# A change to a kernel

A Trainium2 kernel in Tile for eight cores. Each change is traced through the code before it is run; then its result is given, and at the end why.

## The inputs

From the reference program:

~~~python
kernel_name = 'mk_conv_attn_hybrid_d2_conv_nchw384_r2_3d1904'
~~~

The reference program's inputs, by name, type and shape, before any split over the cores:

~~~text
x: bfloat16 [16, 192, 32, 32]
L0_conv_ln_g: bfloat16 [192, 32, 32]
L0_conv_ln_b: bfloat16 [192, 32, 32]
L0_conv_wq_p: bfloat16 [8, 24, 24]
L0_conv_bq_p: bfloat16 [8, 24]
L0_conv_wq_d: bfloat16 [192, 1, 3, 3]
L0_conv_bq_d: bfloat16 [192]
L0_conv_wk_p: bfloat16 [8, 24, 24]
L0_conv_bk_p: bfloat16 [8, 24]
L0_conv_wk_d: bfloat16 [192, 1, 3, 3]
L0_conv_bk_d: bfloat16 [192]
L0_conv_wv_p: bfloat16 [8, 24, 24]
L0_conv_bv_p: bfloat16 [8, 24]
L0_conv_wv_d: bfloat16 [192, 1, 3, 3]
L0_conv_bv_d: bfloat16 [192]
L0_conv_alpha: bfloat16 [8]
L0_conv_w_f: bfloat16 [192, 192]
L0_conv_b_f: bfloat16 [192]
L1_attn_W_qkv: bfloat16 [576, 192]
L1_attn_W_proj: bfloat16 [192, 192]
L1_attn_b_proj: bfloat16 [192]
L1_ffn_gate_w: bfloat16 [192, 4]
L1_ffn_gate_b: bfloat16 [4]
L1_ffn_w1: bfloat16 [4, 192, 768]
L1_ffn_b1: bfloat16 [4, 768]
L1_ffn_w2: bfloat16 [4, 768, 192]
L1_ffn_b2: bfloat16 [4, 192]
~~~

## The kernel

This version passes the check below. Parts that the changes do not touch are left out, as marked.

~~~python
import numpy as np
import ml_dtypes
import concourse.bass as bass
import concourse.tile as tile
from concourse import mybir
from concourse.libnrt import PhysicalAddress
from concourse.kernels.custom_comms.operand import get_peer_info
F32 = mybir.dt.float32
BF = mybir.dt.bfloat16
ACT = mybir.ActivationFunctionType
OP = mybir.AluOpType
AX = mybir.AxisListType
NI = 2
THRESH = 6143.5
SC = 32 ** -0.5
ALL = ("core_a", "core_b", "hbm")
def input_shard_spec():
    return {"x": (ALL, None, None, None)}
def logical_to_pa(arm, rank):
    want = arm.logical - arm.logical % 8 + rank
    for pnc in range(8):
        pa = PhysicalAddress(arm.pa.node_id, arm.pa.rid, pnc)
        if pa.to_logical() == want:
            return pa
    raise AssertionError("rank not on this chip")
def kernel(tc, ins, outs):
    nc = tc.nc
    ins = {k: v[tuple(slice(None) for _ in v.shape)] for k, v in ins.items()}
    out = outs[0][:, :, :, :]
    V = nc.vector
    S = nc.scalar
    G = nc.gpsimd
    PE = nc.tensor
    pid = nc.sync.partition_id()
    scratch = nc.dram_tensor("gather_scratch", [16, 192, 1024], BF)
# ... lines 36 to 42 left out
    with st:
        const = st.enter_context(tc.sbuf_pool(name="const", bufs=1))
        work = st.enter_context(tc.sbuf_pool(name="work", bufs=2))
        small = st.enter_context(tc.sbuf_pool(name="small", bufs=2))
        st2 = ExitStack()
        persist = st.enter_context(tc.sbuf_pool(name="persist", bufs=1))
        xs1p = st.enter_context(tc.sbuf_pool(name="xs1p", bufs=1))
        setup = st2.enter_context(tc.sbuf_pool(name="setup", bufs=1))
        st.enter_context(tc.manual_schedule(engines={mybir.EngineType.PE, mybir.EngineType.Activation, mybir.EngineType.SP, mybir.EngineType.Pool}))
        ps = st.enter_context(tc.psum_pool(name="ps", bufs=4))
        ps2 = st.enter_context(tc.psum_pool(name="ps2", bufs=2))
        def pa(shape, dt=F32):
            t = ps.tile([128, 512], F32, tag="a", name="pa")
            return t
        xin = ins["x"]
        def cview(t):
            return t.rearrange("(k j p) a b -> k p j (a b)", j=4, k=2)
        eps = const.tile([128, 1], F32, name="eps")
        V.memset(eps[:], 1e-5)
        S.preload_act_table_set("natural_log_exp_and_others")
        xraw = [setup.tile([96, 2, 1024], BF, name=f"xraw{b}") for b in range(NI)]
        gsb = setup.tile([96, 2, 1024], BF, name="gsb")
        bsb = setup.tile([96, 2, 1024], BF, name="bsb")
        natw = setup.tile([96, 3, 2, 25], BF, name="natw")
        wdn = setup.tile([96, 3, 2, 9], BF, name="wdn")
        bdn = setup.tile([96, 3, 2], BF, name="bdn")
# ... lines 69 to 78 left out
        wqn = setup.tile([96, 6, 192], BF, name="wqn")
        nc.sync.dma_start(out=wqn[:], in_=ins["L1_attn_W_qkv"].rearrange("(h f) c -> f h c", f=96))
        wpn = setup.tile([96, 2, 192], BF, name="wpn")
        nc.sync.dma_start(out=wpn[:], in_=ins["L1_attn_W_proj"].rearrange("(j p) f -> p j f", p=96))
        wfn = setup.tile([96, 2, 8, 32], BF, name="wfn")
# ... lines 84 to 86 left out
        bpj = setup.tile([96, 2], BF, name="bpj")
        nc.sync.dma_start(out=bpj[:], in_=ins["L1_attn_b_proj"].rearrange("(j p) -> p j", p=96))
        bpr = setup.tile([97, 192], BF, name="bpr")
        nc.sync.dma_start(out=bpr[96:97, :], in_=ins["L1_attn_b_proj"].unsqueeze(0))
        alf = setup.tile([128, 8], BF, name="alf")
        nc.sync.dma_start(out=alf[:], in_=ins["L0_conv_alpha"].partition_broadcast(128))
        resw = const.tile([97, 2, 96], BF, name="resw")
# ... lines 94 to 96 left out
        ident = const.tile([128, 128], BF, name="ident")
        G.memset(ident[:], 1.0)
        G.affine_select(out=ident[:], in_=ident[:], pattern=[[-1, 128]], compare_op=OP.is_equal, fill=0.0, base=0, channel_multiplier=1)
        avg = const.tile([96, 96], F32, name="avg")
        V.memset(avg[:], 1.0 / 96.0)
        wqk = const.tile([128, 8, 3, 64], BF, name="wqk")
        wv = const.tile([128, 8, 3, 32], BF, name="wv")
        G.memset(wqk[:].bitcast(F32), 0.0)
        G.memset(wv[:].bitcast(F32), 0.0)
        wA = setup.tile([96, 3, 2, 9, 32], BF, name="wA")
# ... lines 107 to 109 left out
        for b in range(NI):
            xs.append((xs1p if b else setup).tile([128, 8, 34 * 32], BF, name=f"xs{b}"))
            xc.append(persist.tile([100, 2, 1024], BF, name=f"xc{b}"))
# ... lines 113 to 118 left out
        def image_ln_gen(b):
            st6 = small.tile([96, 4, 6], F32, name="st6")
            for k in range(4):
                V.bn_stats(out=st6[:, k, :], in_=xraw[b][:, k // 2, (k % 2) * 512:(k % 2) * 512 + 512])
            mv = small.tile([96, 2], F32, name="mv")
            V.bn_aggr(out=mv[:], in_=st6[:])
            me = small.tile([96, 2], F32, name="me")
            V.tensor_copy(me[:, 0:1], mv[:, 0:1])
            V.scalar_tensor_tensor(out=me[:, 1:2], in0=mv[:, 0:1], scalar=mv[:, 0:1], in1=mv[:, 1:2], op0=OP.mult, op1=OP.add)
            p = pa(None)
            PE.matmul(p[0:96, 0:2], lhsT=avg[:], rhs=me[:], start=True, stop=True)
            mg = small.tile([96, 2], F32, name="mg")
            V.tensor_copy(mg[:], p[0:96, 0:2])
            var = small.tile([96, 1], F32, name="var")
            V.scalar_tensor_tensor(out=var[:], in0=mg[:, 0:1], scalar=mg[:, 0:1], in1=mg[:, 1:2], op0=OP.mult, op1=OP.subtract)
            rs = small.tile([96, 1], F32, name="rs")
            S.activation(var[:], var[:], ACT.Ln, scale=-1.0, bias=eps[0:96])
            S.activation(rs[:], var[:], ACT.Exp, scale=-0.5)
            nm = small.tile([96, 1], F32, name="nm")
# ... lines 138 to 158 left out
        for w in (2, 0, 1):
# ... lines 160 to 162 left out
            p = ps.tile([128, 1024], BF, tag="a", name="p")
# ... lines 164 to 172 left out
        bmask = const.tile([128, 4, 32], F32, name="bmask")
# ... lines 174 to 177 left out
        ral = const.tile([128, 2], F32, name="ral")
        for j in range(4):
            V.reciprocal(ral[32 * j:32 * j + 32, :], alf[32 * j:32 * j + 32].rearrange("p (k j) -> p j k", j=4)[:, j])
        w1 = const.tile([97, 2, 4, 768], BF, name="w1")
# ... lines 182 to 184 left out
        w2 = const.tile([128, 4, 6, 192], BF, name="w2")
        nc.sync.dma_start(out=w2[:], in_=ins["L1_ffn_w2"].rearrange("e (k p) d -> p e k d", p=128))
        gw = const.tile([97, 2, 4], BF, name="gw")
        nc.sync.dma_start(out=gw[0:96], in_=ins["L1_ffn_gate_w"].rearrange("(j p) e -> p j e", p=96))
        nc.sync.dma_start(out=gw[96:97, 0], in_=ins["L1_ffn_gate_b"].unsqueeze(0))
        b2r = persist.tile([32, 192], BF, name="b2r")
        nc.sync.dma_start(out=b2r[:], in_=ins["L1_ffn_b2"].unsqueeze(0).to_broadcast([8, 4, 192]))
        b2b = const.tile([32, 8, 192], BF, name="b2b")
        G.affine_select(out=b2b[:], in_=b2r[:].unsqueeze(1).to_broadcast([32, 8, 192]), pattern=[[-4, 8], [0, 192]], compare_op=OP.is_ge, fill=0.0, base=0, channel_multiplier=1)
        G.affine_select(out=b2b[:], in_=b2b[:], pattern=[[4, 8], [0, 192]], compare_op=OP.is_ge, fill=0.0, base=3, channel_multiplier=-1)
        wfT = const.tile([128, 2, 192], BF, name="wfT")
        wT = const.tile([96, 2, 3, 6, 32], BF, name="wT")
        w2T = const.tile([97, 2, 192], BF, name="w2T")
        def weight_prep():
            for k in range(2):
                p = ps.tile([128, 1024], BF, tag="a", name="p")
# ... lines 201 to 204 left out
            for ch in range(2):
                p = ps.tile([128, 1024], BF, tag="a", name="p")
# ... lines 207 to 211 left out
            wpT = setup.tile([96, 2, 192], BF, name="wpT")
            p = ps.tile([128, 1024], BF, tag="a", name="p")
# ... lines 214 to 217 left out
            yield
            p = pa(None)
            for f in range(2):
                for m in range(2):
                    PE.matmul(p[0:96, f * 192:f * 192 + 192], lhsT=wpn[:, m, f * 96:f * 96 + 96], rhs=wpT[:, m, :], start=(m == 0), stop=(m == 1), skip_group_check=True)
            S.copy(w2T[0:96], p[0:96, 0:384].rearrange("p (m c) -> p m c", m=2))
            p = pa(None)
            for m in range(2):
                PE.matmul(p[96:97, 0:192], lhsT=bpj[:, m:m + 1], rhs=wpT[:, m, :], start=(m == 0), stop=(m == 1), skip_group_check=True)
            V.tensor_tensor(out=w2T[96:97, 0, :], in0=p[96:97, 0:192], in1=bpr[96:97, :], op=OP.add)
            yield
        RS = [const.tile([128, 8, 6], F32, name=f"rs{b}") for b in range(NI)]
        ones = const.tile([128, 1], F32, name="ones")
        V.memset(ones[:], 1.0)
        GE = [mybir.EngineType.PE, mybir.EngineType.Activation, mybir.EngineType.DVE, mybir.EngineType.Pool, mybir.EngineType.SP]
        osb = const.tile([96, NI, 2, 1024], BF, name="osb")
# ... lines 234 to 236 left out
        TT = [None, None]
        QKV = [None, None]
        AN = [None, None]
        UT = [work.tile([97, 2, 1024], BF, name=f"uT{b}", bufs=1) for b in range(NI)]
        AT = work.tile([97, 2, 1024], BF, name="aT", bufs=1)
        VA = [work.tile([128, 8, 6, 33], BF, name=f"va{b}", bufs=1) for b in range(NI)]
# ... lines 243 to 246 left out
        GATE = [None, None]
        def conv_gen(b):
            qk = work.tile([128, 8, 512], BF, name="qk", bufs=1)
            vs = work.tile([128, 2, 1024], BF, name="vs", bufs=2)
            conv[b] = (qk, vs)
            def v_part():
                for k in range(2):
                    for half in range(2):
                        p = pa(None)
                        for dy in range(3):
                            c = (16 * half + dy) * 32
                            for i in range(4):
                                PE.matmul(p[32 * i:32 * i + 32, :], lhsT=wv[:, 4 * k + i, dy, :], rhs=xs[b][:, 4 * k + i, c:c + 512],
                                          start=(dy == 0), stop=(dy == 2), skip_group_check=True)
                        (S.copy if half and not b else V.tensor_copy)(vs[:, k, half * 512:half * 512 + 512], p[:, :])
                        yield
            def qk_part():
                for tt in range(8):
                    p = pa(None)
                    for h in range(8):
                        ov = p[:, :].rearrange("p (w h d) -> p h w d", w=2, h=8)[:, h]
# ... lines 268 to 271 left out
                        if h == 3:
                            yield
                    (S.copy if tt % 2 and not b else V.tensor_copy)(qk[:, tt, :], p[:, :])
                    yield
            parts = (v_part, qk_part) if b == 0 else (qk_part, v_part)
            for part in parts:
                yield from part()
        def chan_attn_gen(b):
            qk, vs = conv[b]
            pl = pa(None)
            for k in range(2):
                for tt in range(8):
                    PE.matmul(pl[:, k * 128:k * 128 + 128], lhsT=qk[:, tt, 256 + k * 128:384 + k * 128], rhs=qk[:, tt, k * 128:k * 128 + 128],
                              start=(k == 0 and tt == 0), stop=(tt == 7), skip_group_check=True)
            lg = small.tile([128, 2, 128], F32, name="lg", bufs=1)
            for k in range(2):
                V.scalar_tensor_tensor(out=lg[:, k, :], in0=pl[:, k * 128:k * 128 + 128], scalar=ral[:, k:k + 1], in1=bmask[:].rearrange("p j d -> p (j d)"), op0=OP.mult, op1=OP.add)
            mx = small.tile([128, 2], F32, name="mx")
            V.tensor_reduce(out=mx[:], in_=lg[:], axis=AX.X, op=OP.max)
            V.tensor_scalar(out=mx[:], in0=mx[:], scalar1=-1.0, scalar2=None, op0=OP.mult)
            sm = small.tile([128, 2], F32, name="sm")
# ... lines 293 to 295 left out
            at = small.tile([128, 2, 128], BF, name="at", bufs=1)
            V.tensor_tensor(out=at[:], in0=lg[:], in1=sm[:].unsqueeze(2).to_broadcast([128, 2, 128]), op=OP.mult)
            yield
            p = ps.tile([128, 1024], BF, tag="a", name="p")
            for k in range(2):
                PE.transpose(p[:, k * 128:k * 128 + 128], at[:, k, :], ident[:])
            abd = small.tile([128, 2, 128], BF, name="abd", bufs=1)
            V.tensor_copy(abd[:], p[:, 0:256].rearrange("p (k c) -> p k c", k=2))
            yield
            pm = pa(None)
            for k in range(2):
                PE.matmul(pm[:, k * 192:k * 192 + 192], lhsT=abd[:, k, :], rhs=wfT[:, k, :], start=(k == 0), stop=True, skip_group_check=True)
            mt = small.tile([128, 2, 192], BF, name="mt")
            V.tensor_copy(mt[:], pm[:, 0:384].rearrange("p (k c) -> p k c", k=2))
            yield
            t1 = work.tile([128, 8, 192], F32, name="t1", bufs=2)
            t1s[b] = t1
            for tp in range(4):
                p = pa(None)
                for u in range(2):
                    c = (2 * tp + u) * 128
                    for k in range(2):
                        PE.matmul(p[:, u * 192 + k * 96:u * 192 + k * 96 + 96], lhsT=xc[b][0:97, k, c:c + 128], rhs=resw[:, k, :],
                                  start=(u == 0 and k == 0), stop=False, skip_group_check=True)
                    for k in range(2):
                        PE.matmul(p[:, u * 192:u * 192 + 192], lhsT=vs[:, k, c:c + 128], rhs=mt[:, k, :], start=False, stop=(k == 1), skip_group_check=True)
                (V.tensor_copy if b else S.copy)(t1[:, 2 * tp:2 * tp + 2, :], p[:, 0:384].rearrange("p (t c) -> p t c", t=2))
                yield
        def token_ln_gen(src, dst, split):
            tn = work.tile([128, 8, 192], BF, name="tn", bufs=1)
            for half in range(2):
                h0 = 4 * half
                s6 = small.tile([128, 4, 6], F32, name="s6")
                m2 = small.tile([128, 4, 2], F32, name="m2")
# ... lines 330 to 332 left out
                r8 = small.tile([128, 4], F32, name="r8")
                S.activation(r8[:], m2[:, :, 1], ACT.Ln, bias=eps[:])
                S.activation(r8[:], r8[:], ACT.Exp, scale=-0.5)
                n8 = small.tile([128, 4], F32, name="n8")
# ... lines 337 to 344 left out
        def to_channels(tn, dst, halves=(0, 1)):
            for half in halves:
                pp = ps.tile([128, 1024], BF, tag="a", name="p")
                for q in range(4):
                    for ch in range(2):
                        PE.transpose(pp[0:96, ch * 512 + q * 128:ch * 512 + q * 128 + 128], tn[:, half * 4 + q, ch * 96:ch * 96 + 96], ident[:])
                V.tensor_copy(dst[0:96, :, half * 512:half * 512 + 512], pp[0:96, :].rearrange("p (c t) -> p c t", c=2))
                yield
        def qkv_gen(b):
            tT = work.tile([97, 2, 1024], BF, name="tT", bufs=1)
            yield from token_ln_gen(t1s[b], tT, b == 0)
            qT = work.tile([128, 2, 1024], BF, name="qT", bufs=2)
            kT = work.tile([128, 2, 1024], BF, name="kT", bufs=2)
            va = VA[b]
            an = work.tile([128, 8, 192], BF, name=f"an{b}", bufs=1)
            AN[b] = an
            QKV[b] = (qT, kT, va)
            for g in range(2):
                for half in range(2):
                    for w, dst in ((0, kT), (1, qT)):
                        n = 128 if g == 0 else 64
                        p = pa(None)
                        for ch in range(2):
                            PE.matmul(p[0:n, :], lhsT=wT[:, ch, w, 4 * g:4 * g + n // 32, :], rhs=tT[0:96, ch, half * 512:half * 512 + 512], start=(ch == 0), stop=(ch == 1))
                        (S.copy if w and not b else V.tensor_copy)(dst[0:n, g, half * 512:half * 512 + 512], p[0:n, :])
                        yield
            for tp in range(4):
                p = pa(None)
                for u in range(2):
                    tt = 2 * tp + u
# ... lines 375 to 377 left out
                yield
        off = [sum(1024 - 128 * z for z in range(kt)) for kt in range(9)]
        PT = {}
        late = []
        def score_gen(b, pr):
            qT, kT, va = QKV[b]
            if not late:
                st2.close()
                late.append(st.enter_context(tc.sbuf_pool(name="late", bufs=1, reuse_waits="tile")))
            pT = late[0].tile([128, 2, off[8]], BF, name="pT", bufs=2)
            PT[b, pr] = pT
            for kt in range(8):
                L = 1024 - 128 * kt
                for q0 in range(0, L, 512):
                    n = min(512, L - q0)
                    p2 = ps2.tile([128, 2, 512], F32, tag="s", name="p2")
                    for u in range(2):
                        h = 2 * pr + u
                        g, i = h // 4, h % 4
                        PE.matmul(p2[:, u, 0:n], lhsT=kT[32 * i:32 * i + 32, g, kt * 128:kt * 128 + 128],
                                  rhs=qT[32 * i:32 * i + 32, g, kt * 128 + q0:kt * 128 + q0 + n], start=True, stop=True)
                    S.activation(pT[:, :, off[kt] + q0:off[kt] + q0 + n], p2[:, :, 0:n], ACT.Exp, scale=SC)
                    if q0 == 0:
                        dg = pT[:, :, off[kt]:off[kt] + 128]
                        G.affine_select(out=dg, in_=dg, pattern=[[0, 2], [1, 128]], compare_op=OP.is_ge, fill=0.0, base=0, channel_multiplier=-1)
                    yield
        def pv_gen(b, pr):
            qT, kT, va = QKV[b]
            pT = PT[b, pr]
            anv = AN[b][:].rearrange("p t (h d) -> p t h d", d=32)
            for qh in range(2):
                p = pa(None)
                pvw = p[:, 0:264].rearrange("p (t u d) -> p t u d", t=4, u=2)
                for q in range(4):
                    qt = 4 * qh + q
                    for u in range(2):
                        for kt in range(qt + 1):
                            o = off[kt] + (qt - kt) * 128
                            PE.matmul(pvw[:, q, u, :], lhsT=pT[:, u, o:o + 128], rhs=va[:, kt, 2 * pr + u, :],
                                      start=(q == 0 and u == 0 and kt == 0), stop=(kt == qt), skip_group_check=True)
                    if q < 3:
                        yield
                rsum = RS[b][:, 4 * qh:4 * qh + 4, 2 * pr:2 * pr + 2]
                V.reciprocal(rsum, pvw[:, :, :, 32])
                V.tensor_tensor(out=anv[:, 4 * qh:4 * qh + 4, 2 * pr:2 * pr + 2, :], in0=pvw[:, :, :, 0:32],
                                in1=rsum.unsqueeze(3).to_broadcast([128, 4, 2, 32]), op=OP.mult)
                yield
        def guard_gen(b):
            ok = small.tile([128, 8, 6], F32, name="ok", bufs=1)
            cnt = small.tile([128, 1], F32, name="cnt", bufs=1)
            V.tensor_scalar(out=ok[:], in0=RS[b][:], scalar1=1e-30, scalar2=None, op0=OP.is_ge)
            V.scalar_tensor_tensor(out=ok[:], in0=RS[b][:], scalar=1e30, in1=ok[:], op0=OP.is_le, op1=OP.mult)
            V.tensor_reduce(out=cnt[:], in_=ok[:].rearrange("p t h -> p (t h)"), axis=AX.X, op=OP.add)
            yield
            p = pa(None)
            PE.matmul(p[0:1, 0:1], lhsT=cnt[:], rhs=ones[:], start=True, stop=True)
            flag = small.tile([1, 1], mybir.dt.int32, name="flag", bufs=2)
            V.tensor_scalar(out=flag[:], in0=p[0:1, 0:1], scalar1=THRESH, scalar2=None, op0=OP.is_lt)
            yield
            fv = nc.values_load(flag[0:1, 0:1], engines=GE, min_val=0, max_val=1)
            with tc.If(fv > 0, preferred_fallthrough_block=False):
                exact_attention(b)
            yield
        def exact_attention(b):
            qT, kT, va = QKV[b]
            an = AN[b]
            pool = late[0].tile([128, off[8] * 2], BF, name="pT", bufs=2)
            wide = pool[:, 0:1920]
            row = pool[:, 1920:3968].bitcast(F32)
            prow = pool[:, 3968:4992]
            pcol = pool[:, 4992:6016]
            qb = pool[:, 6016:6272].rearrange("p (g c) -> p g c", g=2)
            G.memset(wide, 0.0)
            G.affine_select(out=wide, in_=wide, pattern=[[-1, 1920]], compare_op=OP.is_ge, fill=-3.0e38, base=896, channel_multiplier=1)
            rst = late[0].tile([128, 3], F32, name="rst", bufs=1)
            with tc.For_i(0, 8, 1) as qt:
                V.tensor_copy(qb[:, 0, :], qT[:, 0, bass.ds(qt * 128, 128)])
                V.tensor_copy(qb[0:64, 1, :], qT[0:64, 1, bass.ds(qt * 128, 128)])
                for h in range(6):
                    g, i = h // 4, h % 4
                    p2 = ps2.tile([128, 2, 512], F32, tag="s", name="p2")
                    for u in range(2):
                        PE.matmul(p2[:, u, :], lhsT=qb[32 * i:32 * i + 32, g, :], rhs=kT[32 * i:32 * i + 32, g, u * 512:u * 512 + 512], start=True, stop=True)
                    V.tensor_tensor(out=row, in0=p2[:].rearrange("p u n -> p (u n)"), in1=wide[:, bass.ds(896 - qt * 128, 1024)], op=OP.add)
                    V.tensor_reduce(out=rst[:, 0:1], in_=row, axis=AX.X, op=OP.max)
                    V.tensor_scalar(out=rst[:, 0:1], in0=rst[:, 0:1], scalar1=-SC, scalar2=None, op0=OP.mult)
                    S.activation(prow, row, ACT.Exp, scale=SC, bias=rst[:, 0:1], accum_out=rst[:, 1:2])
                    V.reciprocal(rst[:, 2:3], rst[:, 1:2])
                    pt = ps.tile([128, 1024], BF, tag="a", name="p")
                    for kt in range(8):
                        PE.transpose(pt[:, kt * 128:kt * 128 + 128], prow[:, kt * 128:kt * 128 + 128], ident[:])
                    V.tensor_copy(pcol, pt[:])
                    po = pa(None)
                    for kt in range(8):
                        PE.matmul(po[:, 0:32], lhsT=pcol[:, kt * 128:kt * 128 + 128], rhs=va[:, kt, h, 0:32], start=(kt == 0), stop=(kt == 7))
                    V.tensor_scalar(out=an[:, bass.ds(qt, 1), h * 32:h * 32 + 32].rearrange("p o d -> p (o d)"), in0=po[:, 0:32], scalar1=rst[:, 2:3], scalar2=None, op0=OP.mult)
        def proj_gen(b):
            t1 = t1s[b]
            aT = AT
            yield from to_channels(AN[b], aT)
            for tp in range(4):
                p = pa(None)
                for u in range(2):
                    tt = 2 * tp + u
                    for ch in range(2):
                        n = 97 if ch == 0 else 96
                        PE.matmul(p[:, u * 192:u * 192 + 192], lhsT=aT[0:n, ch, tt * 128:tt * 128 + 128], rhs=w2T[0:n, ch, :], start=(u == 0 and ch == 0), stop=(ch == 1), skip_group_check=True)
                V.tensor_tensor(out=t1[:, 2 * tp:2 * tp + 2, :], in0=p[:, 0:384].rearrange("p (t c) -> p t c", t=2), in1=t1[:, 2 * tp:2 * tp + 2, :], op=OP.add)
                yield
        def gate_gen(b):
            t2 = t1s[b]
            uT = UT[b]
            yield from token_ln_gen(t2, uT, False)
            pg = pa(None)
            for tt in range(8):
                for ch in range(2):
                    n = 97 if ch == 0 else 96
                    PE.matmul(pg[:, tt * 4:tt * 4 + 4], lhsT=uT[0:n, ch, tt * 128:tt * 128 + 128], rhs=gw[0:n, ch, :], start=(tt == 0 and ch == 0), stop=(ch == 1), skip_group_check=True)
            sc = small.tile([128, 8, 4], F32, name="sc")
            GATE[b] = sc
            gm = small.tile([128, 8], F32, name="gm")
            pgv = pg[:, 0:32].rearrange("p (t e) -> p t e", e=4)
            V.tensor_reduce(out=gm[:], in_=pgv, axis=AX.X, op=OP.max)
            V.tensor_tensor(out=sc[:], in0=pgv, in1=gm[:].unsqueeze(2).to_broadcast([128, 8, 4]), op=OP.subtract)
            S.activation(sc[:], sc[:], ACT.Exp)
            V.tensor_reduce(out=gm[:], in_=sc[:], axis=AX.X, op=OP.add)
            V.reciprocal(gm[:], gm[:])
            V.tensor_tensor(out=sc[:], in0=sc[:], in1=gm[:].unsqueeze(2).to_broadcast([128, 8, 4]), op=OP.mult)
            wn = small.tile([128, 8, 4], F32, name="wn")
            cm = small.tile([128, 8, 3], F32, name="cm")
            V.memset(wn[:], 0.0)
            for d in range(1, 4):
                m = 4 - d
                V.tensor_tensor(out=cm[:, :, 0:m], in0=sc[:, :, 0:m], in1=sc[:, :, d:4], op=OP.is_ge)
                V.tensor_tensor(out=wn[:, :, 0:m], in0=wn[:, :, 0:m], in1=cm[:, :, 0:m], op=OP.add)
                V.tensor_scalar(out=cm[:, :, 0:m], in0=cm[:, :, 0:m], scalar1=-1.0, scalar2=1.0, op0=OP.mult, op1=OP.add)
                V.tensor_tensor(out=wn[:, :, d:4], in0=wn[:, :, d:4], in1=cm[:, :, 0:m], op=OP.add)
            V.scalar_tensor_tensor(out=sc[:], in0=wn[:], scalar=1.5, in1=sc[:], op0=OP.is_gt, op1=OP.mult)
            V.tensor_reduce(out=gm[:], in_=sc[:], axis=AX.X, op=OP.add)
            V.tensor_scalar(out=gm[:], in0=gm[:], scalar1=1e-9, scalar2=None, op0=OP.add)
            V.reciprocal(gm[:], gm[:])
            V.tensor_tensor(out=sc[:], in0=sc[:], in1=gm[:].unsqueeze(2).to_broadcast([128, 8, 4]), op=OP.mult)
            scb = small.tile([128, 32], BF, name="scb")
            V.tensor_copy(scb[:], sc[:].rearrange("p t e -> p (t e)"))
            yield
        def bias_gen(b):
            t2 = t1s[b]
            scb = small.tile([128, 32], BF, name="scb")
            V.tensor_copy(scb[:], GATE[b][:].rearrange("p t e -> p (t e)"))
            pgt = ps.tile([128, 1024], BF, tag="a", name="p")
            PE.transpose(pgt[0:32, 0:128], scb[:], ident[:])
            gT = small.tile([32, 128], BF, name="gT")
            V.tensor_copy(gT[:], pgt[0:32, 0:128])
            yield
            for tp in range(4):
                p = pa(None)
                for u in range(2):
                    PE.matmul(p[:, u * 192:u * 192 + 192], lhsT=gT[:], rhs=b2b[:, 2 * tp + u, :], start=(u == 0), stop=True, skip_group_check=True)
                V.tensor_tensor(out=t2[:, 2 * tp:2 * tp + 2, :], in0=p[:, 0:384].rearrange("p (t c) -> p t c", t=2), in1=t2[:, 2 * tp:2 * tp + 2, :], op=OP.add)
                yield
        HT = {}
        YB = {}
        def w1_gen(b, half, e):
            hT = late[0].tile([128, 6, 512], BF, name="hT", bufs=3)
            HT[b, half, e] = hT
            uT = UT[b]
            for kp in range(3):
                p2 = ps2.tile([128, 2, 512], F32, tag="s", name="p2")
                for u in range(2):
                    k = 2 * kp + u
                    for ch in range(2):
                        n = 97 if ch == 0 else 96
                        PE.matmul(p2[:, u, :], lhsT=w1[0:n, ch, e, k * 128:k * 128 + 128], rhs=uT[0:n, ch, half * 512:half * 512 + 512], start=(ch == 0), stop=(ch == 1))
                S.activation(hT[:, 2 * kp:2 * kp + 2, :], p2[:], ACT.Gelu)
                yield
        def w2_gen(b, half, e):
# ... lines 554 to 556 left out
            if e == 0:
                YB[b, half] = late[0].tile([128, 4, 192], BF, name="yb", bufs=2)
            yb = YB[b, half]
            for qp in range(2):
                p = pa(None)
                for u in range(2):
                    q = 2 * qp + u
                    for k in range(6):
                        PE.matmul(p[:, u * 192:u * 192 + 192], lhsT=hT[:, k, q * 128:q * 128 + 128], rhs=w2[:, e, k, :], start=(u == 0 and k == 0), stop=(k == 5), skip_group_check=True)
                    if u == 0:
                        yield
# ... lines 568 to 573 left out
        def out_gen(b, half):
            yb = YB[b, half]
            pp = ps.tile([128, 1024], BF, tag="a", name="p")
            for q in range(4):
                for ch in range(2):
                    PE.transpose(pp[0:96, ch * 512 + q * 128:ch * 512 + q * 128 + 128], yb[:, q, ch * 96:ch * 96 + 96], ident[:])
            V.tensor_copy(osb[:, b, :, half * 512:half * 512 + 512], pp[0:96, :].rearrange("p (c t) -> p c t", c=2))
            gather(b, half * 512, 512)
            yield
        def gather(b, c0, n):
            for ch in range(2):
                nc.sync.dma_start(out=out[b, ch * 96:ch * 96 + 96].rearrange("c i j -> c (i j)")[:, c0:c0 + n], in_=osb[:, b, ch, c0:c0 + n])
            with tc.collective(replica_groups=[list(range(8))], shared_outs=[scratch[:]], sems=1, alternate_barrier_sems=True) as cc:
                for arm in tc.SwitchCoreId([mybir.EngineType.Pool]):
                    r = arm.logical % 8
                    if r != 0:
                        pa0 = logical_to_pa(arm, 0)
                        info = get_peer_info(arm.pa, pa0)
                        for ch in range(2):
                            cc.remote_dma(scratch[2 * r + b, ch * 96:ch * 96 + 96, c0:c0 + n], osb[:, b, ch, c0:c0 + n], remote_sem=cc.sems[0],
                                          pid=info.peer_pid, routing_id=info.peer_routing_id, dma_engine_mask=info.peer_dma_mask)
                    else:
# ... lines 596 to 598 left out
                        for rr in range(1, 8):
                            pr_ = logical_to_pa(arm, rr)
                            inc += 2 * bin(get_peer_info(pr_, arm.pa).peer_dma_mask).count("1")
                        cc.wait_inc(cc.sems[0], inc, acquire=[view])
                        ov = out[2:16].rearrange("(r b) c i j -> b r c (i j)", b=2)[b, :, :, c0:c0 + n]
                        nc.gpsimd.dma_start(out=ov, in_=view)
        clock = {"P": 16.0, "A": 18.0, "V": 19.0, "G": 22.0, "D": 16.0}
        table = ["E"]
        slots = {"a": [16.0] * 4, "s": [16.0] * 2}
        done = {}
        HOP = 0.06
        class Stream:
            def __init__(self, name, gen, specs, prio):
                self.name, self.gen, self.specs, self.prio = name, gen, specs, prio
                self.i = 0
                self.held = None
            def start(self):
                spec = self.specs[self.i]
                t = clock["P"] if spec.get("pe", 0) else 0.0
                for k in spec.get("needs", ()):
                    if k not in done:
                        return None
                    t = max(t, done[k])
                if spec.get("chain", True) and self.i and spec.get("after", True):
                    t = max(t, done[self.name, self.i - 1])
                if spec.get("acq"):
                    t = max(t, min(slots[spec["acq"]]))
                return t
            def emit(self):
                spec = self.specs[self.i]
                t = self.start()
                if spec.get("acq"):
                    pool = slots[spec["acq"]]
                    self.held = (pool, pool.index(min(pool)))
                    pool[self.held[1]] = 1e9
                if spec.get("pe", 0):
                    t += spec["pe"]
                    clock["P"] = t
                for eng, dur, *tab in spec.get("post", ()):
                    u = max(t + HOP, clock[eng])
                    if tab and tab[0] != table[0]:
                        table[0] = tab[0]
                        u += 1.3
                    t = u + dur
                    clock[eng] = t
                if spec.get("rel"):
                    pool, k = self.held
                    pool[k] = t
                done[self.name, self.i] = t
                self.i += 1
                if spec.get("key"):
                    done[spec["key"]] = t
                if next(self.gen, "end") == "end":
                    assert self.i >= len(self.specs), self.name
                if self.i == len(self.specs):
                    done[self.name] = t
                    assert next(self.gen, "end") == "end", self.name
        def plan(streams):
            while True:
                best = None
                for sm in streams:
                    if sm.i == len(sm.specs):
                        continue
                    t = sm.start()
                    if t is None:
                        continue
                    k = (max(t - clock["P"], 0.12), sm.prio)
                    if best is None or k < best[0]:
                        best = (k, sm)
                if best is None:
                    break
                LOG.append((best[1].name, best[1].i, best[1].start(), clock["P"]))
                best[1].emit()
                LOG[-1] += (clock["P"], done[best[1].name, best[1].i - 1])
            assert all(sm.i == len(sm.specs) for sm in streams), [(sm.name, sm.i) for sm in streams if sm.i < len(sm.specs)]
        def lazy(f, *a):
            yield from f(*a)
        streams = []
        LOG = []
        def add(name, gen, specs, prio):
            streams.append(Stream(name, gen, specs, prio))
        done["x0"] = 26.6
        add("ln1", image_ln_gen(1), [
            dict(pe=0.1, post=[("V", 2.6), ("A", 0.5, "E")], needs=["x0"]),
            dict(post=[("V", 1.7), ("D", 2.4), ("G", 1.0)]),
            dict(post=[("V", 1.7), ("D", 2.4), ("G", 1.0)], key="x1")], 0)
        add("wp", weight_prep(), [
            dict(pe=0.3, post=[("A", 0.5)], acq="a", rel=1), dict(pe=0.5, post=[("A", 1.1)], acq="a", rel=1),
            dict(pe=0.2, post=[("A", 0.4)], acq="a", rel=1), dict(pe=0.5, post=[("A", 0.6)], acq="a", rel=1)], 4)
        def att(b):
            o = 1 - b
            vq = [dict(pe=0.85, post=[("A" if not b and i % 2 else "V", 0.6)], acq="a", rel=1, after=False, needs=[f"x{b}"]) for i in range(4)]
            qq = []
            for i in range(8):
                qq.append(dict(pe=0.45, acq="a", after=False, needs=[f"x{b}"] + (["ca0a"] if b else [])))
                qq.append(dict(pe=0.45, rel=1, after=False, post=[("A" if not b and i % 2 else "V", 0.6)]))
            cv = vq + qq if b == 0 else qq + vq
            cv[-1]["key"] = f"conv{b}"
            add(f"cv{b}", conv_gen(b), cv, 0 if b == 0 else 5)
            add(f"ca{b}", lazy(chan_attn_gen, b), [
                dict(pe=1.0, post=[("V", 1.0), ("A", 0.8, "E"), ("V", 0.5)], acq="a", rel=1, key=f"ca{b}a", needs=[f"conv{b}"] + (["ca0"] if b else [])),
                dict(pe=0.15, post=[("V", 0.25)], acq="a", rel=1),
                dict(pe=0.3, post=[("V", 0.5)], acq="a", rel=1, needs=["wp"])]
                + [dict(pe=0.5, post=[("V" if b else "A", 0.5)], acq="a", rel=1, after=(i == 0), key=f"t1{b}{i}") for i in range(4)], 1 if b == 0 else 5)
            ln = []
            for h in range(2):
                ln.append(dict(post=[("V", 1.5), ("A", 0.4, "E"), ("V", 0.8 if b == 0 else 1.3)], after=False, needs=[f"t1{b}{2 * h + 1}"] + (["qkv0", "ga0"] if b else [])))
                ln.append(dict(pe=0.6, post=[("V", 0.6)], acq="a", rel=1, key=f"tT{b}{h}"))
            kq = []
            for g in range(2):
                for h in range(2):
                    for w in range(2):
                        kq.append(dict(pe=0.55, post=[("A" if w and not b else "V", 0.6)], acq="a", rel=1, after=False, key=f"kq{b}{g}{h}{w}", needs=[f"tT{b}{h}"]))
            vv = [dict(pe=0.45, post=[("V", 0.5)], acq="a", rel=1, after=False, key=f"va{b}{i}") for i in range(4)]
            add(f"qkv{b}", lazy(qkv_gen, b), ln + kq + vv, 1 if b == 0 else 5)
            prev2 = {(0, 0): [], (0, 1): [], (0, 2): ["pv00"], (1, 0): ["pv01"], (1, 1): ["pv02"], (1, 2): ["pv10"]}
            for pr in range(3):
                st_ = []
                kt_last = {}
                for kt in range(8):
                    L = 1024 - 128 * kt
                    for q0 in range(0, L, 512):
                        n = min(512, L - q0)
                        nd = [f"kq{b}{pr // 2}{h}{w}" for h in range(2) for w in range(2)] + ["wp", "cv0", "ca0"]
                        if kt == 0 and q0 == 0:
                            nd = nd + prev2[b, pr] + ([f"sc{b}{pr - 1}"] if pr else (["sc02"] if b else []))
                        kt_last[kt] = len(st_)
                        st_.append(dict(pe=0.1 + n / 1700.0, post=[("A", 0.19 + 2 * n / 1430.0, "E")], acq="s", rel=1, after=False, needs=nd))
                add(f"sc{b}{pr}", lazy(score_gen, b, pr), st_, 2)
                pv_ = []
                for qh in range(2):
                    for q in range(4):
                        kt = 4 * qh + q
                        d = dict(pe=0.03 * 2 * (kt + 1), after=False, needs=[(f"sc{b}{pr}", kt_last[kt]), f"va{b}{kt // 2}"] + ([f"pv{b}{pr - 1}"] if pr and kt == 0 else []))
                        if q == 0:
                            d["acq"] = "a"
                        if q == 3:
                            d["rel"] = 1
                            d["post"] = [("V", 0.6)]
                        pv_.append(d)
                add(f"pv{b}{pr}", lazy(pv_gen, b, pr), pv_, 4 if (b, pr) == (0, 0) else 6)
            add(f"gd{b}", lazy(guard_gen, b), [
                dict(post=[("V", 0.4)], needs=[f"pv{b}2"]), dict(pe=0.1, post=[("V", 0.2)], acq="a", rel=1), dict(pe=0.4, post=[("V", 0.1)], extra=1.5)], 3)
            pj = [dict(pe=0.45, post=[("V", 0.6)], acq="a", rel=1, needs=[f"gd{b}"], key=f"aT{b}0"), dict(pe=0.45, post=[("V", 0.6)], acq="a", rel=1, after=False, key=f"aT{b}1")]
            pj += [dict(pe=0.45, post=[("V", 0.5)], acq="a", rel=1, after=False, needs=[f"aT{b}{i // 2}"], key=f"t2{b}{i}") for i in range(4)]
            add(f"pj{b}", lazy(proj_gen, b), pj, 3)
            ga = []
            for h in range(2):
                ga.append(dict(post=[("V", 1.5), ("A", 0.4, "E"), ("V", 1.3)], after=False, needs=[f"t2{b}{2 * h + 1}"] + (["qkv1"] if b else [])))
                ga.append(dict(pe=0.6, post=[("V", 0.6)], acq="a", rel=1, key=f"uT{b}{h}"))
            ga.append(dict(pe=0.3, post=[("V", 0.3), ("A", 0.3, "E"), ("V", 2.5)], acq="a", rel=1))
            add(f"ga{b}", lazy(gate_gen, b), ga, 3)
            add(f"bi{b}", lazy(bias_gen, b), [dict(pe=0.1, post=[("V", 0.2)], acq="a", rel=1, needs=[f"ga{b}"])]
                + [dict(pe=0.2, post=[("V", 0.5)], acq="a", rel=1, after=(i == 0)) for i in range(4)], 7)
        att(0)
        att(1)
        units = [(b, h, e) for b in range(NI) for h in range(2) for e in range(4)]
        for n_, (b, h, e) in enumerate(units):
            nm = f"{b}{h}{e}"
            p1 = f"w1{units[n_ - 1][0]}{units[n_ - 1][1]}{units[n_ - 1][2]}" if n_ else None
            p2_ = f"w2{units[n_ - 1][0]}{units[n_ - 1][1]}{units[n_ - 1][2]}" if n_ else None
            w1n = [f"uT{b}{h}"] + ([p1] if p1 else ["sc12"]) + (["w2%d%d%d" % units[n_ - 3]] if n_ >= 3 else [])
            add(f"w1{nm}", lazy(w1_gen, b, h, e), [dict(pe=1.07, post=[("A", 0.92, "L")], acq="s", rel=1, after=False, needs=w1n) for _ in range(3)], 8)
            w2n = [f"w1{nm}", f"ga{b}", f"bi{b}"] + ([p2_] if p2_ else [])
            w2s = []
            for qp in range(2):
                w2s.append(dict(pe=0.6, acq="a", after=False, needs=w2n))
                w2s.append(dict(pe=0.6, rel=1, after=False, post=[("V", 0.6)]))
            add(f"w2{nm}", lazy(w2_gen, b, h, e), w2s, 9)
            if e == 3:
                add(f"ou{b}{h}", lazy(out_gen, b, h), [dict(pe=0.5, post=[("V", 0.6)], acq="a", rel=1, needs=[f"w2{nm}"])], 7)
        plan(streams)
        print("PLAN", clock)
        for x in LOG:
            print("LOG %s.%d start %.2f pe0 %.2f pe1 %.2f done %.2f" % x)
~~~

## The check

Each version is built for the chip and then run in the instruction-level simulator with its race detector on. The run must end, and the outputs must be finite and agree with the reference within bounds. A version can fail by a data race, a semaphore race, a deadlock, NaN or inf, wrong values, a read of memory that it has not written, or a refusal by the build. The simulator fills memory that was never written with NaN and refuses most reads of bytes that still belong to an earlier tile. Tile gives a tile its slot at its first write; tiles of one tag take their slots in the order in which the code first writes them, while other ready work may be reordered; a deadlock over slots is found when the kernel is built.

## Change 1, to the kernel above

~~~diff
--- before.py
+++ after.py
@@ -441,21 +441,24 @@
         def exact_attention(b):
             qT, kT, va = QKV[b]
             an = AN[b]
-            pool = late[0].tile([128, off[8] * 2], BF, name="pT", bufs=2)
-            wide = pool[:, 0:1920]
-            row = pool[:, 1920:3968].bitcast(F32)
-            prow = pool[:, 3968:4992]
-            pcol = pool[:, 4992:6016]
-            qb = pool[:, 6016:6272].rearrange("p (g c) -> p g c", g=2)
+            ga = work.tile([128, 8, 512], BF, name="qk", bufs=1)[:].rearrange("p t c -> p (t c)")
+            gb = work.tile([128, 2, 1024], BF, name="vs", bufs=2)
+            wide = ga[:, 0:1920]
+            row = ga[:, 1920:3968].bitcast(F32)
+            prow = gb[:, 0]
+            pcol = gb[:, 1]
+            qb = small.tile([128, 2, 128], BF, name="qb", bufs=1)
             G.memset(wide, 0.0)
             G.affine_select(out=wide, in_=wide, pattern=[[-1, 1920]], compare_op=OP.is_ge, fill=-3.0e38, base=896, channel_multiplier=1)
-            rst = late[0].tile([128, 3], F32, name="rst", bufs=1)
+            rst = small.tile([128, 3], F32, name="rst", bufs=1)
+            p2 = ps2.tile([128, 2, 512], F32, tag="s", name="p2")
+            pt = ps.tile([128, 1024], BF, tag="a", name="p")
+            po = pa(None)
             with tc.For_i(0, 8, 1) as qt:
                 V.tensor_copy(qb[:, 0, :], qT[:, 0, bass.ds(qt * 128, 128)])
                 V.tensor_copy(qb[0:64, 1, :], qT[0:64, 1, bass.ds(qt * 128, 128)])
                 for h in range(6):
                     g, i = h // 4, h % 4
-                    p2 = ps2.tile([128, 2, 512], F32, tag="s", name="p2")
                     for u in range(2):
                         PE.matmul(p2[:, u, :], lhsT=qb[32 * i:32 * i + 32, g, :], rhs=kT[32 * i:32 * i + 32, g, u * 512:u * 512 + 512], start=True, stop=True)
                     V.tensor_tensor(out=row, in0=p2[:].rearrange("p u n -> p (u n)"), in1=wide[:, bass.ds(896 - qt * 128, 1024)], op=OP.add)
@@ -463,11 +466,9 @@
                     V.tensor_scalar(out=rst[:, 0:1], in0=rst[:, 0:1], scalar1=-SC, scalar2=None, op0=OP.mult)
                     S.activation(prow, row, ACT.Exp, scale=SC, bias=rst[:, 0:1], accum_out=rst[:, 1:2])
                     V.reciprocal(rst[:, 2:3], rst[:, 1:2])
-                    pt = ps.tile([128, 1024], BF, tag="a", name="p")
                     for kt in range(8):
                         PE.transpose(pt[:, kt * 128:kt * 128 + 128], prow[:, kt * 128:kt * 128 + 128], ident[:])
                     V.tensor_copy(pcol, pt[:])
-                    po = pa(None)
                     for kt in range(8):
                         PE.matmul(po[:, 0:32], lhsT=pcol[:, kt * 128:kt * 128 + 128], rhs=va[:, kt, h, 0:32], start=(kt == 0), stop=(kt == 7))
                     V.tensor_scalar(out=an[:, bass.ds(qt, 1), h * 32:h * 32 + 32].rearrange("p o d -> p (o d)"), in0=po[:, 0:32], scalar1=rst[:, 2:3], scalar2=None, op0=OP.mult)
@@ -652,6 +653,7 @@
                     assert self.i >= len(self.specs), self.name
                 if self.i == len(self.specs):
                     done[self.name] = t
+                    done[self.name + "!"] = clock["P"]
                     assert next(self.gen, "end") == "end", self.name
         def plan(streams):
             while True:
@@ -702,7 +704,7 @@
                 + [dict(pe=0.5, post=[("V" if b else "A", 0.5)], acq="a", rel=1, after=(i == 0), key=f"t1{b}{i}") for i in range(4)], 1 if b == 0 else 5)
             ln = []
             for h in range(2):
-                ln.append(dict(post=[("V", 1.5), ("A", 0.4, "E"), ("V", 0.8 if b == 0 else 1.3)], after=False, needs=[f"t1{b}{2 * h + 1}"] + (["qkv0", "ga0"] if b else [])))
+                ln.append(dict(post=[("V", 1.5), ("A", 0.4, "E"), ("V", 0.8 if b == 0 else 1.3)], after=False, needs=[f"t1{b}{2 * h + 1}"] + ([("qkv0", 3)] if b else [])))
                 ln.append(dict(pe=0.6, post=[("V", 0.6)], acq="a", rel=1, key=f"tT{b}{h}"))
             kq = []
             for g in range(2):
@@ -711,7 +713,7 @@
                         kq.append(dict(pe=0.55, post=[("A" if w and not b else "V", 0.6)], acq="a", rel=1, after=False, key=f"kq{b}{g}{h}{w}", needs=[f"tT{b}{h}"]))
             vv = [dict(pe=0.45, post=[("V", 0.5)], acq="a", rel=1, after=False, key=f"va{b}{i}") for i in range(4)]
             add(f"qkv{b}", lazy(qkv_gen, b), ln + kq + vv, 1 if b == 0 else 5)
-            prev2 = {(0, 0): [], (0, 1): [], (0, 2): ["pv00"], (1, 0): ["pv01"], (1, 1): ["pv02"], (1, 2): ["pv10"]}
+            prev2 = {(0, 0): [], (0, 1): [], (0, 2): ["pv00!"], (1, 0): ["pv01!"], (1, 1): ["pv02!"], (1, 2): ["pv10!"]}
             for pr in range(3):
                 st_ = []
                 kt_last = {}
@@ -738,13 +740,13 @@
                         pv_.append(d)
                 add(f"pv{b}{pr}", lazy(pv_gen, b, pr), pv_, 4 if (b, pr) == (0, 0) else 6)
             add(f"gd{b}", lazy(guard_gen, b), [
-                dict(post=[("V", 0.4)], needs=[f"pv{b}2"]), dict(pe=0.1, post=[("V", 0.2)], acq="a", rel=1), dict(pe=0.4, post=[("V", 0.1)], extra=1.5)], 3)
+                dict(post=[("V", 0.4)], needs=[f"pv{b}2", "ca1"]), dict(pe=0.1, post=[("V", 0.2)], acq="a", rel=1), dict(pe=0.4, post=[("V", 0.1)], extra=1.5)], 3)
             pj = [dict(pe=0.45, post=[("V", 0.6)], acq="a", rel=1, needs=[f"gd{b}"], key=f"aT{b}0"), dict(pe=0.45, post=[("V", 0.6)], acq="a", rel=1, after=False, key=f"aT{b}1")]
             pj += [dict(pe=0.45, post=[("V", 0.5)], acq="a", rel=1, after=False, needs=[f"aT{b}{i // 2}"], key=f"t2{b}{i}") for i in range(4)]
             add(f"pj{b}", lazy(proj_gen, b), pj, 3)
             ga = []
             for h in range(2):
-                ga.append(dict(post=[("V", 1.5), ("A", 0.4, "E"), ("V", 1.3)], after=False, needs=[f"t2{b}{2 * h + 1}"] + (["qkv1"] if b else [])))
+                ga.append(dict(post=[("V", 1.5), ("A", 0.4, "E"), ("V", 1.3)], after=False, needs=[f"t2{b}{2 * h + 1}", ("qkv1", 3)] + ([("ga0", 3)] if b else [])))
                 ga.append(dict(pe=0.6, post=[("V", 0.6)], acq="a", rel=1, key=f"uT{b}{h}"))
             ga.append(dict(pe=0.3, post=[("V", 0.3), ("A", 0.3, "E"), ("V", 2.5)], acq="a", rel=1))
             add(f"ga{b}", lazy(gate_gen, b), ga, 3)
@@ -757,7 +759,7 @@
             nm = f"{b}{h}{e}"
             p1 = f"w1{units[n_ - 1][0]}{units[n_ - 1][1]}{units[n_ - 1][2]}" if n_ else None
             p2_ = f"w2{units[n_ - 1][0]}{units[n_ - 1][1]}{units[n_ - 1][2]}" if n_ else None
-            w1n = [f"uT{b}{h}"] + ([p1] if p1 else ["sc12"]) + (["w2%d%d%d" % units[n_ - 3]] if n_ >= 3 else [])
+            w1n = [f"uT{b}{h}"] + ([p1] if p1 else ["sc12"]) + (["w2%d%d%d!" % units[n_ - 3]] if n_ >= 3 else [])
             add(f"w1{nm}", lazy(w1_gen, b, h, e), [dict(pe=1.07, post=[("A", 0.92, "L")], acq="s", rel=1, after=False, needs=w1n) for _ in range(3)], 8)
             w2n = [f"w1{nm}", f"ga{b}", f"bi{b}"] + ([p2_] if p2_ else [])
             w2s = []
~~~

### Trace

1. Diff, hunk by hunk.
- `exact_attention`: scratch moves from `late` tag `pT` to `work` tags `qk` (1 slot) and `vs` (2 slots). `qb` and `rst` move to `small`. `p2`, `pt`, `po` are created once, before the `For_i`.
- `Stream.emit`: adds key `name + "!"`, with time `clock["P"]`.
- `qkv1` LN steps: need `("qkv0", 3)` in place of `qkv0` and `ga0`.
- `prev2`: the "!" keys, for `pT` (2 slots).
- `gd{b}`: also needs `ca1`.
- `ga` LN steps: both images need `("qkv1", 3)`; `ga1` also needs `("ga0", 3)`.
- `w1n`: "!" key of the unit three back, for `hT` (3 slots).

2. Shapes of the new scratch. `qk` is [128, 8, 512], flattened to 4096 bf16. `wide` takes 0:1920 and `row` takes 1920:3968, which is 2048 bf16 or 1024 fp32, starting at byte 3840, a multiple of 4. The end, 3968, is below 4096. `gb[:, 0]` and `gb[:, 1]` are 1024 bf16 each, which fits eight blocks of 128. `qb` is [128, 2, 128], as the old view was. The PSUM shapes are unchanged; one `p2[:, u, :]` is 512 fp32, one bank. Engines are unchanged: the Pool writes only `wide` in SBUF.

3. Are bytes read before a write? `qb[0:64, 1]` is written, and `qb[64:128, 1]` is not. For h=0..3, g=0 and i=0..3 read `qb[:, 0]`. For h=4, 5, g=1 and i=0, 1 read partitions 0..63 only. `row` is written whole by the `tensor_tensor` before the max, and `prow` by the `activation` before the transposes. `pt` receives eight blocks before the copy to `pcol`. `po[:, 0:32]` begins with `start=(kt == 0)`. `rst` columns 0, 1, 2 are each written before they are read.

4. Does keeping one `p2`, `pt` and `po` over all heads create a race? From h=0 to h=1, the matmul into `p2` overwrites what `V.tensor_tensor(out=row, ...)` read. These are accesses to one tile, so the tracker orders the write after that read; likewise `pt` against the `pcol` copy and `po` against the final `tensor_scalar`. From qt=0 to qt=1 and up to 7, the loop's back edge is a full barrier. The Trainium skill's PSUM page says that a `first_mm` clears bits over the whole bank: `po` uses one accumulation group per bank, so no second open group is harmed.

5. Slot of `qk`, with one buffer. First writes run conv 0, conv 1, exact 0, exact 1. If exact 0 came before the readers of image 1's `qk`, the one slot would be asked for too early. Those readers are the `pl` matmuls of `chan_attn_gen(1)`. `needs=[f"pv{b}2", "ca1"]` makes all seven `ca1` steps precede `gd0`, so every `qk` reader is already traced. For `vs`, exact 0 follows vs0 and vs1, whose readers end in `ca0` and `ca1`; exact 1 is the fourth tile of two slots. Both are free in time.

6. PSUM slots at the If. `pt` and `po` need two of four "a" slots. Which generators hold an "a" tile across a yield? `qk_part` (finished, by `ca1`), `pv_gen` and `w2_gen`. At `gd0`, pv0x is over; pv10 may be open, and pv11 waits for pv10, so one is held. `w2` needs `ga0`, which follows `gd0`. At `gd1` no pv is open, and the `w2` chain holds at most one. One plus two is three. No "s" tile is held over a yield. The count fits.

7. `tn`, one buffer. The old order was qkv0, ga0, qkv1, ga1. Now `("qkv0", 3)` admits qkv1 after the fourth emit of qkv0. The specs place LN, transpose, LN, transpose at 0..3, so index 3 holds the last use of `tn` by the specs; the token LN body is partly left out. Then `("qkv1", 3)` gates ga0 and `("ga0", 3)` gates ga1. The order is qkv0, qkv1, ga0, ga1, with no overlap.

8. `tT`, also one buffer. Its readers in qkv0 are the K/Q emits 4..11 and the V emits 12..15, and the new key does not cover them. Could kq1 be put on the PE queue before them? PE is manually ordered, so that would close a cycle: kq1 waits for tT1, whose slot waits for a later qkv0 matmul.

9. The planner decides step 8. Emits of qkv0 have priority 1; ca1 and qkv1 have 5, and every ca1 emit asks for the same "a" pool, so qkv0 wins each tie once `tT01` is done. For qkv1 to get ahead, `t111` must exist before then. After `ca0a`, cv1 needs 8×0.9 + 4×0.85 = 10.6 µs of PE time. Then ca1 needs 1.0+1.0+0.8+0.5, followed by 0.4, 0.8 and two t1 steps: roughly 6 µs. Over the same span ca0's remainder is about 3 µs and qkv0's two LN and transpose rounds are about 3.3 and 3.9 µs before contention. DVE copies of cv1 add delay, but a total near 17 µs is against roughly 10 to 13. The twelve emits then come out first. This closes on the estimated schedule, not on an explicit key.

10. Planner cycles. `gd0` needs `ca1`, which needs `conv1`, `ca0` and `wp`; none needs `gd0`. `ga0` needs qkv1 step 3, which needs `t11*` and qkv0 step 3. `sc12` needs `pv10!`, which needs sc10 and va1. Tuple keys exist, since `done[self.name, self.i] = t` sets them. No cycle appears.

11. The "!" keys are set in the same branch as `done[self.name]`, so emission order still puts sc02 after all of pv00 and w1 of unit n after w2 of unit n-3. Only the estimated time moves. `pT` and `hT` keep their release before reuse; `exact_attention` no longer takes a `pT` slot.

12. `AT` is a single tile shared by both images. pj1 waits for gd1, hence pv12, and sc12 waits for `pv10!`; pj0 starts after gd0 with equal priority and an earlier place in the list. The later gd0 shortens the gap but leaves several microseconds of sc1x and pv1x work.

13. Space. `small` gains 512 bytes for `qb` and one padded `rst`, and `late` loses `rst`. The total cannot be formed from the printed lines, and the growth is small.

14. Weighing. No certain fault appears. The riskiest new access is the first write of image 1's `tT` under `("qkv0", 3)`; the priority 1 of `qkv0` with the shared "a" slots, and cv1's long path, close it. A deadlock there is the remaining possibility. The forecast is that the version passes.

Verdict before the run: it passes the check (chance of passing: 76 in 100).

### Result

The version passed the check.

## Why change 1 passed

A near version deadlocked:

~~~text
concourse.bass_interp.DeadlockException: Deadlock detected!
Tile p_1891 (needed by I-1860, BassTileConditionalBlock from kernel.py::438) is waiting for a slot of tag 'a' of pool 'ps' (bufs=4); only 1 of that tag's slots is held (by pa_1813), but this control-flow block can't start until as many are free as its body uses.
If the tiles on a line above must be live at the same time, raise bufs= for their tag or give some of them another tag.
Core 0, ins I-2051, InstMatmult from kernel.py::416 deadlocked waiting for instruction I-1860, BassTileConditionalBlock from kernel.py::438 to start in instruction I-2051
[cut]
~~~

From that version to this one:

~~~diff
--- before.py
+++ after.py
@@ -452,4 +452,7 @@
             G.affine_select(out=wide, in_=wide, pattern=[[-1, 1920]], compare_op=OP.is_ge, fill=-3.0e38, base=896, channel_multiplier=1)
             rst = small.tile([128, 3], F32, name="rst", bufs=1)
+            p2 = ps2.tile([128, 2, 512], F32, tag="s", name="p2")
+            pt = ps.tile([128, 1024], BF, tag="a", name="p")
+            po = pa(None)
             with tc.For_i(0, 8, 1) as qt:
                 V.tensor_copy(qb[:, 0, :], qT[:, 0, bass.ds(qt * 128, 128)])
@@ -457,5 +460,4 @@
                 for h in range(6):
                     g, i = h // 4, h % 4
-                    p2 = ps2.tile([128, 2, 512], F32, tag="s", name="p2")
                     for u in range(2):
                         PE.matmul(p2[:, u, :], lhsT=qb[32 * i:32 * i + 32, g, :], rhs=kT[32 * i:32 * i + 32, g, u * 512:u * 512 + 512], start=True, stop=True)
@@ -465,9 +467,7 @@
                     S.activation(prow, row, ACT.Exp, scale=SC, bias=rst[:, 0:1], accum_out=rst[:, 1:2])
                     V.reciprocal(rst[:, 2:3], rst[:, 1:2])
-                    pt = ps.tile([128, 1024], BF, tag="a", name="p")
                     for kt in range(8):
                         PE.transpose(pt[:, kt * 128:kt * 128 + 128], prow[:, kt * 128:kt * 128 + 128], ident[:])
                     V.tensor_copy(pcol, pt[:])
-                    po = pa(None)
                     for kt in range(8):
                         PE.matmul(po[:, 0:32], lhsT=pcol[:, kt * 128:kt * 128 + 128], rhs=va[:, kt, h, 0:32], start=(kt == 0), stop=(kt == 7))
~~~

The fragile place is the slot count at `with tc.If(fv > 0, ...)`. The rule comes from the message: the block cannot start until as many slots of a tag are free as its body uses. Here `pt` and `po` are made once, before `tc.For_i`, so the body uses two of the four "a" slots.

The near version made both inside `for h in range(6)`: 12 tiles, which likely claim all four slots. `pa_1813` held one, leaving three free. I-2051, the named matmul, is `PE.matmul(pvw[:, q, u, :], ...)` in `pv_gen`, which keeps its tile across `if q < 3: yield`. It waited for the block, while the block waited for a slot; `pa_1813` is likely that open `pv` tile. Tile found this, so no program reached a chip.

The kernel before change 1 also made tiles per head. There `["qkv0", "ga0"]` put image 1's attention after `ga0`, hence after `gd0`, so no image 1 `pv` tile could be open at `gd0`. For an open `qk_part` tile at `gd0`, or an open `w2` tile at `gd1`, no printed key does this; only the planned order does. (`w2` cannot be open at `gd0`, since it needs `ga0`.) Change 1 replaces that need with `("qkv0", 3)` and so lets `pv10` be open at `gd0`; one held plus two used is three of four.

The trace in hindsight. Step 6 decided it: it found that `pv10` may be open at `gd0` and counted one plus two against four. It did not state the whole-block rule, which the message supplies.

Step 9 is false in "about 3.3 and 3.9 µs": both rounds of `qkv0` have the same specs, 1.5 + 0.4 + 0.8 + 0.6 + 0.6 = 3.9 each, before hops. The comparison survives.

Steps 9 and 12 rest on planner estimates, and step 8's claim that the V emits read `tT` rests on left-out lines. The pass settles the doubts over `tT`, `AT`, `tn` and space for this build. The schedule with `qkv1` ahead is not run.

To carry over. When a change lets other work overlap a conditional block, count the slots of each tag that the block's whole body uses, loop tiles included, and add the tiles that generators hold across a yield at that point in the manual order.
